# A change to a kernel

A Trainium2 kernel in Tile. Each change is traced through the code before it is run; then its result is given, and at the end why.

## The inputs

The reference program's inputs, by name, type and shape:

~~~text
L0_attn_x: float32 [8, 512, 128]
L0_attn_W_in: float32 [4, 128, 776]
L0_attn_conv_w: float32 [4, 512, 4]
L0_attn_conv_b: float32 [4, 512]
L0_attn_dt_bias: float32 [4, 8]
L0_attn_A_log: float32 [4, 8]
L0_attn_D: float32 [4, 8]
L0_attn_gate_norm_w: float32 [4, 256]
L0_attn_W_out: float32 [4, 256, 128]
L0_attn_block_norm_w: float32 [4, 128]
L0_attn_final_norm_w: float32 [128]
L0_ffn_norm_weight: float32 [128]
L0_ffn_router_w: float32 [8, 128]
L0_ffn_sw1: float32 [128, 512]
L0_ffn_sb1: float32 [512]
L0_ffn_sw2: float32 [512, 128]
L0_ffn_sb2: float32 [128]
L0_ffn_ew1: float32 [8, 128, 512]
L0_ffn_eb1: float32 [8, 512]
L0_ffn_ew2: float32 [8, 512, 128]
L0_ffn_eb2: float32 [8, 128]
L0_c: float32 [8, 128]
L0_wmod: float32 [128, 768]
~~~

## The kernel

This version passes the check below. Parts that the changes do not touch are left out, as marked.

~~~python
from contextlib import ExitStack
import concourse.bass as bass
import concourse.tile as tile
from concourse import mybir
from concourse._compat import with_exitstack
from concourse.masks import make_identity
F32 = mybir.dt.float32
I32 = mybir.dt.int32
AF = mybir.ActivationFunctionType
ALU = mybir.AluOpType
AX = mybir.AxisListType
PSUM = bass.MemoryType.PSUM
P = 128
Q = 128
HD = 32
# ... lines 16 to 21 stand in the diff
    0.333190968,
    -0.248429818,
    0.191060051,
# ... lines 25 to 57 left out
):
    nc = tc.nc
    B, L, DM = x.shape
    NL, _, NPROJ = W_in.shape
    DI = W_out.shape[1]
    NH = D.shape[1]
    E, _, FH = ew1.shape
    NC = L // Q
    NB = DI // P
    NX = NB + 2
    KT = conv_w.shape[2]
    HB = P // HD
    FK = FH // P
# ... lines 71 to 74 left out
    NT = (2 * T + E * (TT - 1)) // TT
    RW = DM + 2
    const = ctx.enter_context(tc.tile_pool(name="const", bufs=1))
    stay = ctx.enter_context(tc.tile_pool(name="stay", bufs=B // 2))
    small = ctx.enter_context(tc.tile_pool(name="small", bufs=4))
    norm = ctx.enter_context(tc.tile_pool(name="norm", bufs=4))
    into = ctx.enter_context(tc.tile_pool(name="into", bufs=3))
# ... lines 82 to 108 left out
    mhalf = const.tile([P, 2 * NC], F32, name="mhalf")
# ... lines 110 to 112 left out
    scb = const.tile([P, B, P], F32, name="scb")
# ... lines 114 to 145 left out
    def layernorm_mod(xt, scale, shift, ht, name, on_pool):
        st = small.tile([P, NC, 6], F32, tag="st", name=f"st{name}")
        mv = small.tile([P, NC, 2], F32, tag="mv", name=f"mv{name}")
        rs = small.tile([P, NC], F32, tag="rs", name=f"rs{name}")
# ... lines 150 to 175 left out
    def rms_transposed(b, eps, wcol, name, bank, pool, on_pool=False):
        ht = hs[b]
        ss = small.tile([P, NC], F32, tag="ss", name=f"ss{name}")
        squares(ht, ss)
        yield
        rs = small.tile([P, NC], F32, tag="rs", name=f"rr{name}")
        rsqrt(rs, ss, 1.0 / DM, eps)
        yield
        hn = norm.tile([P, NC, DM], F32, tag="hn", name=f"hn{name}")
# ... lines 185 to 190 left out
        pt = bank(f"pt{name}")
# ... lines 192 to 196 left out
    hTs, hp, xp, xs = {}, {}, {}, {}
    G2 = 2 * NC
    fp = ctx.enter_context(tc.tile_pool(name="fp", bufs=1))
    fx = ctx.enter_context(tc.tile_pool(name="fx", bufs=B // 2))
    frow = ctx.enter_context(tc.tile_pool(name="frow", bufs=2))
    f2 = ctx.enter_context(tc.tile_pool(name="f2", bufs=2))
    lists = ctx.enter_context(tc.tile_pool(name="lists", bufs=1, space=bass.MemoryType.DRAM))
    rwT = fp.tile([P, E], F32, name="rwT")
    b1 = fp.tile([P, E1, FK], F32, name="b1")
# ... lines 206 to 211 left out
    taken = [fp.tile([P, E], F32, name="taken0")]
    xg = lists.tile([E * ER + TT, RW], F32, name="xg")
    yg = lists.tile([2 * T + NT * TT, DM], F32, name="yg")
    mods = lists.tile([B, 4, DM], F32, name="mods")
# ... lines 216 to 228 left out
    def prepare_experts(pool):
# ... lines 230 to 232 left out
        mod, mag = (pool.tile([P, NH, Q], F32, tag="dV", name=n)[:, :4, :DM] for n in ("mod", "mag"))
# ... lines 234 to 238 left out
        nc.gpsimd.iota(rank, pattern=[[-1, E]], base=E, channel_multiplier=0, **exact)
        nc.gpsimd.iota(base, pattern=[[ER, E]], base=0, channel_multiplier=0, **exact)
        yield
        nc.vector.tensor_scalar_max(mag[:B, :2, :], mag[:B, :2, :], 0.25)
        for k in range(2):
            nc.vector.scalar_tensor_tensor(
                mod[:B, 3 * k, :], mag[:B, 2 + k, :], -1.0, mag[:B, k, :], ALU.add, ALU.mult
            )
        nc.gpsimd.tensor_sub(below, upto, ident)
        nc.gpsimd.iota(tok, pattern=[[L, 2], [1, NC]], base=0, channel_multiplier=NC, **exact)
# ... lines 249 to 251 left out
        nc.sync.dma_start(mods, mod[:B])
        yield
        with nc.allow_non_contiguous_dma(reason="small parameters, laid out once"):
            nc.sync.dma_start(rwT, router_w.rearrange("e d -> d e"))
            nc.sync.dma_start(b1[:, :E, :], eb1.rearrange("e (k p) -> p e k", p=P))
            nc.sync.dma_start(b1[:, E, :], sb1.rearrange("(k p) -> p k", p=P))
# ... lines 258 to 264 stand in the diff
        for d in dims:
# ... lines 266 to 274 stand in the diff
        for _ in range(3):
            nc.vector.tensor_mul(t, y, y)
            nc.vector.scalar_tensor_tensor(t, t, -0.5, v, ALU.mult, ALU.mult)
            nc.vector.scalar_tensor_tensor(y, t, 1.5, y, ALU.add, ALU.mult)
# ... lines 279 to 300 stand in the diff
            nc.sync.dma_start(
                md[-1].rearrange("p k d -> p (k d)"), mods[b].rearrange("k d -> (k d)").partition_broadcast(P)
# ... lines 303 to 315 stand in the diff
        mv = small.tile([P, G2, 2], F32, tag="pmv", name=f"mvF{g}")[:, :n]
        for i in range(len(seqs)):
            yield one("DVE", 1.3), (), None
            st = small.tile([P, NC, 6], F32, tag="st", name=f"stF{g}_{i}")
            for s in range(NC):
# ... lines 321 to 330 stand in the diff
            if j % 2 == 0:
                yield one("ACT", 0.85), (), None
            nc.scalar.activation(
                h[:, j, :], xt[:, j, :], AF.Identity, bias=off[:, j : j + 1], scale=rs[:, j : j + 1]
# ... lines 335 to 350 stand in the diff
            if j % 2 == 0:
                yield one("ACT", 0.75), (), None
# ... lines 353 to 366 stand in the diff
                pr[:, j * E : (j + 1) * E],
                hTx[b0 + j // NC][:, j % NC * P : (j % NC + 1) * P],
                rwT,
# ... lines 370 to 372 left out
        def t3(tag):
            return f2.tile([P, G2, E], F32, tag=tag, name=f"{tag}{g}")[:, :n]
        def t2(tag):
            return f2.tile([P, G2], F32, tag=tag, name=f"{tag}{g}")[:, :n]
# ... lines 377 to 382 stand in the diff
        rk = rank.unsqueeze(1).to_broadcast([P, n, E])
        nc.vector.tensor_scalar_add(p, p, 1.0)
        nc.vector.reciprocal(p, p)
# ... lines 386 to 394 left out
        yield one("DVE", 1.8), (), None
        rest = t3("rest")
        nc.vector.scalar_tensor_tensor(rest, oh1, -2.0, p, ALU.mult, ALU.add)
# ... lines 398 to 404 stand in the diff
        while w < n:
            dst = t3(f"sum{w}")
            nc.vector.tensor_copy(dst[:, :w, :], src[:, :w, :])
            nc.vector.tensor_add(dst[:, w:, :], src[:, w:, :], src[:, : n - w, :])
            src, w = dst, 2 * w
# ... lines 410 to 419 stand in the diff
        for c, w in enumerate((m1, m2)):
            nc.vector.tensor_mul(rows[c][:, :, DM], w, den)
        pos = rest
        nc.vector.tensor_add(
            pos, pp[:, :m].rearrange("p (s e) -> p s e", e=E), base.unsqueeze(1).to_broadcast([P, n, E])
        )
        for c, oh in enumerate((oh1, oh2)):
            nc.vector.tensor_mul(oh, oh, pos)
            ix = frow.tile([P, G2], mybir.dt.uint32, tag=f"ix{c}", name=f"ix{c}_{g}")[:, :n]
            at = t2(f"at{c}")
            nc.vector.tensor_reduce(at, oh, AX.X, ALU.add)
            nc.vector.tensor_copy(ix, at)
            for j in range(n):
                scatters.append((g, rows[c][:, j, :], ix[:, j : j + 1]))
    scatters = []
    def send():
        for g, seqs in enumerate(sets):
            for k in range(2 * NC * len(seqs)):
                last = k == 2 * NC * len(seqs) - 1
                yield one("POOL", 1.27), (("sorted", g),), ("sent", g) if last else None
                of, row, ix = scatters.pop(0)
                assert of == g
                scatter(xg, row, ix, "rows")
    def scatter(to, of, ix, group):
        i = nc.gpsimd.indirect_dma_start(
            out=to, out_offset=bass.IndirectOffsetOnAxis(ap=ix, axis=0), in_=of, in_offset=None
        )
# ... lines 447 to 453 stand in the diff
    def pbank(name):
        pool, tag = psP, "p"
        if spare:
            pool, tag = spare[0]
            spare.append(spare.pop(0))
        return pool.tile([P, 512], F32, tag=tag, name=name)
# ... lines 460 to 496 stand in the diff
        ahead = carve("scb", E, ER // TT)
# ... lines 498 to 506 stand in the diff
        )
        c = carve("wm", E)
        nc.vector.tensor_reduce(c, full, AX.X, ALU.add)
        ends = carve("wm", E)
        nc.vector.tensor_copy(ends, c)
        for e in range(1, E):
            nc.vector.tensor_add(ends[:, e : e + 1], ends[:, e - 1 : e], c[:, e : e + 1])
        starts = carve("wm", E)
        nc.vector.tensor_sub(starts, ends, c)
        def wide(v):
            return v.unsqueeze(1).to_broadcast([P, NT, E])
        yield one("DVE", 4.5), (), None
        mine, past = carve("scb", NT, E), carve("wm", NT, E)
# ... lines 520 to 522 left out
        at, ex, row = (carve("wm", NT) for _ in range(3))
        nc.vector.tensor_reduce(ex, past, AX.X, ALU.add)
        nc.vector.tensor_tensor(past, tiles, wide(starts), ALU.subtract)
        nc.vector.tensor_mul(past, past, mine)
        nc.vector.tensor_reduce(at, past, AX.X, ALU.add)
        nc.vector.tensor_scalar_mul(row, ex, float(ER))
        nc.vector.scalar_tensor_tensor(row, at, float(TT), row, ALU.mult, ALU.add)
        nc.vector.tensor_scalar_min(ex, ex, float(E - 1))
        tab["to"] = to = fp.tile([P, 2, NT], mybir.dt.int32, name="to")
        nc.vector.tensor_copy(to[:1, 0, :], ex[:1])
        nc.vector.tensor_copy(to[:1, 1, :], row[:1])
        tab["b1"] = bs = carve("wm", NT, FK)
        for k in range(FK):
            yield one("DVE", 1.1), (), None
            nc.vector.tensor_mul(past, mine, wide(b1[:, :E, k]))
# ... lines 538 to 543 stand in the diff
        for of, lag, serial, gives in streams:
            due.update(gives)
            heads.append(dict(of=of, lag=lag, serial=serial, at=0.0))
            advance(heads[-1])
        while True:
            best = None
# ... lines 550 to 557 stand in the diff
                    best = start + h["lag"], start, h
# ... lines 559 to 565 stand in the diff
            if gives is not None:
                when[gives] = at
                due.discard(gives)
# ... lines 569 to 571 left out
        assert all(h["next"] is None for h in heads)
    with ExitStack() as actx:
        wp = actx.enter_context(tc.tile_pool(name="wp", bufs=2))
        htp = actx.enter_context(tc.tile_pool(name="htp", bufs=4))
        szp = actx.enter_context(tc.tile_pool(name="szp", bufs=4))
        grp = actx.enter_context(tc.tile_pool(name="grp", bufs=3))
        wk = actx.enter_context(tc.tile_pool(name="wk", bufs=2))
        w3 = actx.enter_context(tc.tile_pool(name="w3", bufs=3))
        df = actx.enter_context(tc.tile_pool(name="df", bufs=6))
        rows = actx.enter_context(tc.tile_pool(name="rows", bufs=3, space=bass.MemoryType.DRAM))
        psX = actx.enter_context(tc.tile_pool(name="psX", bufs=1, space=PSUM))
        psY = actx.enter_context(tc.tile_pool(name="psY", bufs=2, space=PSUM))
        psO = actx.enter_context(tc.tile_pool(name="psO", bufs=2, space=PSUM))
        U = NL * B
        NI = U * NC
        n = NC * NH
# ... lines 588 to 594 stand in the diff
            nc.sync.dma_start(Wi[l], W_in[l])
            Wo[l] = wp.tile([P, NB, DM], F32, tag="Wo", name=f"Wo{l}")
# ... lines 597 to 602 left out
        def load_x(b):
            if b % 2 == 0:
                xp[b // 2] = fx.tile([P, 2, NC, DM], F32, tag="x", name=f"x{b}")
                hp[b // 2] = stay.tile([P, 2, NC, DM], F32, tag="h", name=f"h{b}")
            xs[b] = xp[b // 2][:, b % 2]
            nc.sync.dma_start(xs[b], x[b].rearrange("(s p) d -> p s d", p=P))
        def enter(b):
            xt = xs[b]
            yield
            pm = pbank(f"pmA{b}")
            nc.tensor.matmul(pm[:, : 2 * DM], scb[:, b, :], wm[:, : 2 * DM], start=True, stop=True)
            md = into.tile([P, 2, DM], F32, tag="md", name=f"mdA{b}")
# ... lines 615 to 621 left out
        def renorm_squares(u):
            ss[u] = small.tile([P, NC], F32, tag="ss", name=f"ss_{u}")
            squares(hs[u % B], ss[u])
        def renorm_rate(u):
            rss[u] = small.tile([P, NC], F32, tag="rs", name=f"rr_{u}")
            rsqrt(rss[u], ss.pop(u), 1.0 / DM, 1e-5)
        def renorm_scale(u):
            hns[u] = norm.tile([P, NC, DM], F32, tag="hn", name=f"hn_{u}")
            rs = rss.pop(u)
            for s in range(NC):
                nc.scalar.activation(hns[u][:, s, :], hs[u % B][:, s, :], AF.Copy, scale=rs[:, s : s + 1])
        def renorm_turn(u):
            l = u // B + 1
            hn = hns.pop(u)
            pt = pbank(f"pt_{u}")
# ... lines 637 to 645 left out
        def project_z(v, k):
            l = v // B
            pz[v, k] = pbank(f"pz{v}_{k}")
            nc.tensor.matmul(pz[v, k][:, :L], Wi[l][:, k * P : (k + 1) * P], hT[v], start=True, stop=True)
        def conv_first(v, k):
            l = v // B
            if k == 0:
                xbc[v] = xbp.tile([P, NX, L], F32, tag="xbc", name=f"xbc{v}")
            nc.scalar.activation(
# ... lines 655 to 657 left out
                bias=cbias[:, l, k : k + 1],
                scale=cw[:, l, k, KT - 1 : KT],
# ... lines 660 to 670 left out
        def silu(v, half):
            if half == 0:
                sz[v] = szp.tile([P, NB, L], F32, tag="sz", name=f"sz{v}")
            ks = slice(half * NX // 2, (half + 1) * NX // 2)
            nc.scalar.activation(xbc[v][:, ks, :], xbc[v][:, ks, :], AF.Silu)
            nc.scalar.activation(sz[v][:, half, :], pz.pop((v, half))[:, :L], AF.Silu)
# ... lines 677 to 735 left out
        def sums_a(g):
            m = GROUP * n
            a = aa.pop(g)
            pcs[g] = pc = pbank(f"pc{g}")
            nc.tensor.matmul(pc[:, :m], upto, a, start=True, stop=True)
            nc.tensor.matmul(pc[:, m : 2 * m], ones, a, start=True, stop=True)
            nc.tensor.matmul(pc[:m, 2 * m : 2 * m + Q], a, upto, start=True, stop=True)
        def sums_b(g):
            m = GROUP * n
            pc = pcs.pop(g)
            cums[g] = grp.tile([P, m], F32, tag="cum", name=f"cum{g}")
            nc.vector.tensor_copy(cums[g], pc[:, :m])
            edec[g] = ed = grp.tile([P, 2, m], F32, tag="edec", name=f"edec{g}")
            nc.vector.tensor_tensor(ed[:, 0, :], pc[:, m : 2 * m], cums[g], ALU.subtract)
            ct = wk.tile([P, 2, Q], F32, tag="ct", name=f"ct{g}")
            nc.scalar.copy(ct[:m, 0, :], pc[:m, 2 * m : 2 * m + Q])
            nc.scalar.activation(ct[:m, 1, :], pc[:m, 2 * m : 2 * m + Q], AF.Exp)
            nc.scalar.activation(ed[:, 1, :], pc[:, m : 2 * m], AF.Exp)
# ... lines 754 to 759 stand in the diff
            g, bi = divmod(u, GROUP)
            return u, s, g, bi * n + s * NH
        def decay_rows(i):
            u, s, g, h0 = where(i)
            dV[i] = df.tile([P, NH, Q], F32, tag="dV", name=f"dV{i}")
            nc.sync.dma_start(dV[i], crow[g][0, h0 : h0 + NH, :].partition_broadcast(P))
            if s == 1:
                ecum[u] = wk.tile([P, NB, NC - 1, Q], F32, tag="ecum", name=f"ecum{u}")
                for k in range(NB):
                    for j in range(HB):
                        r0 = h0 + k * HB + j
                        nc.sync.dma_start(
# ... lines 772 to 783 stand in the diff
            nc.gpsimd.affine_select(
                out=dV[i],
                in_=dV[i],
                pattern=[[0, NH], [1, Q]],
                compare_op=ALU.is_ge,
                fill=-1e30,
                base=0,
# ... lines 791 to 797 stand in the diff
        def ptx(i):
            if i not in px3:
                px3[i] = psX.tile([P, 512], F32, tag="x", name=f"ptx{i}")
            return px3[i]
        def transposes(i):
            u, s, g, h0 = where(i)
            t = item_slice(i)
            w = DI if s == NC - 1 else DI + P
            pt = ptx(i)
# ... lines 807 to 814 stand in the diff
            w = 2 if s < NC - 1 else 1
            xds[i] = w3.tile([P, 2, NH, HD], F32, tag="xd", name=f"xd{i}")
            nc.gpsimd.tensor_mul(
                xds[i][:, :w],
                xv.unsqueeze(1).to_broadcast([P, w, NH, HD]),
                dts[g][:, :w, h0 : h0 + NH].unsqueeze(3).to_broadcast([P, w, NH, HD]),
            )
        def gram(i):
            u, s, g, h0 = where(i)
            t = item_slice(i)
            pg[i] = ptx(i + 1)[:, DI + P :]
            nc.tensor.matmul(pg[i], xbc[u][:, NB, t], xbc[u][:, NB + 1, t], start=True, stop=True)
        def mix(i):
            Ms[i] = dV.pop(i)
            nc.vector.tensor_mul(Ms[i], Ms[i], pg.pop(i).unsqueeze(1).to_broadcast([P, NH, Q]))
        def state_out(i):
            u, s, g, h0 = where(i)
# ... lines 832 to 853 left out
        def state_decay(i):
            u, s, g, h0 = where(i)
# ... lines 856 to 864 left out
        def state_next(i):
            u, s, g, h0 = where(i)
# ... lines 867 to 875 left out
        def chunk_out(i):
            u, s, g, h0 = where(i)
# ... lines 878 to 899 left out
        def gate(i):
            u, s, g, h0 = where(i)
            gs[i] = wk.tile([P, NB, Q], F32, tag="g", name=f"g{i}")
            nc.vector.tensor_mul(gs[i], py.pop(i)[:, :NB, :], sz[u][:, :, item_slice(i)])
        def square(i):
            sqs[i] = wk.tile([P, NB, Q], F32, tag="sq", name=f"sq{i}")
            nc.scalar.activation(sqs[i], gs[i], AF.Square)
        def project_out(i):
            l = i // NC // B
            g, sq = gs.pop(i), sqs.pop(i)
            c = i % 2
            if c == 0:
                po[i // 2] = psO.tile([P, 512], F32, tag="o", name=f"po{i}")
                last_po[:] = [po[i // 2]]
            pp = po[i // 2]
            for k in range(NB):
                nc.tensor.matmul(
                    pp[:, 2 * DM + c : 2 * DM + c + 1], sq[:, k, :], ones[:, 0:1], start=(k == 0), stop=(k == NB - 1)
                )
            for k in range(NB):
                nc.tensor.matmul(
                    pp[:, c * DM : (c + 1) * DM], g[:, k, :], Wo[l][:, k, :], start=(k == 0), stop=(k == NB - 1)
                )
        def out_scale(i):
# ... lines 924 to 931 stand in the diff
                for c in range(2):
                    b, s = i // NC % B, i % NC - 1 + c
                    nc.vector.scalar_tensor_tensor(
                        hs[b][:, s, :], pp[:, c * DM : (c + 1) * DM], rs[:, c : c + 1], hs[b][:, s, :], ALU.mult, ALU.add
                    )
        def item(i):
            return 0 <= i < NI
        def unit(v):
            return 0 <= v < U
        first = B // GROUP
        stages = (
            ("exp", 4, 5, softplus_exp),
            ("log", 5, None, softplus_log_a),
            ("log", 7, None, softplus_log_b),
            ("sums", 9, 9, sums_a),
            ("rows", 9, 9, sums_b),
# ... lines 948 to 969 left out
        for t in range(-NC * LEAD - EARLY, TAIL):
# ... lines 971 to 1017 left out
            if item(t):
                mix(t)
# ... lines 1020 to 1023 left out
            if item(t - 1):
                gate(t - 1)
                square(t - 1)
            if item(t - 2):
                project_out(t - 2)
            if j == 3 and v + 1 >= B and unit(v + 1):
                project_dt(v + 1, True)
            if item(t + 1):
# ... lines 1032 to 1037 stand in the diff
            if s == 0 and later(u - 2):
                renorm_rate(u - 2)
            if unit(vc):
# ... lines 1041 to 1046 stand in the diff
                px.pop((vc, jc))
            for key in list(gens):
                if not step(gens[key]):
# ... lines 1050 to 1052 left out
            stage("sums", p)
# ... lines 1054 to 1056 left out
            for kind in ("exp", "log", "end", "rows"):
                stage(kind, p)
            if unit(v):
                project_x(v, j)
                conv_first(v, j)
            if j in (1, 2) and unit(v - 1):
# ... lines 1063 to 1070 stand in the diff
                dst = w12[k] if k == 0 else w12[k].rearrange("p (k o) -> p k o", o=DM)
                nc.sync.dma_start(dst, w)
# ... lines 1073 to 1090 stand in the diff
                    lambda: state_out(t),
                    (("xd", t), ("st", t - 1), ("gate", t - 2)),
                    ("py", t),
                )
            if item(t - 1):
                piece(one("PE", 1.1), lambda: chunk_out(t - 1), (("mix", t - 1), ("st", t - 1)), ("out", t - 1))
            if item(t):
                piece(one("POOL", 0.6), lambda: state_decay(t), (("st", t - 1),), ("decay", t))
            if item(t + 1):
                piece(one("POOL", 1.05), lambda: weigh(t + 1), (("xT", t + 1),), ("xd", t + 1))
            if item(t):
                piece(one("DVE", 1.15), lambda: mix(t), (("exp", t), ("gram", t)), ("mix", t))
            if item(t - 3):
                piece(one("DVE", 0.55 * (t % 2 == 0)), lambda: out_add(t - 3), (("rate", t - 3),), ("add", t - 3))
            if item(t):
                piece(
                    one("DVE", 0.43 * (s > 0) + 0.42 * (0 < s < NC - 1)),
                    lambda: state_next(t),
                    (("py", t), ("decay", t)),
# ... lines 1110 to 1130 stand in the diff
                )
# ... lines 1132 to 1165 stand in the diff
            arrange(streams)
    fc = ctx.enter_context(tc.tile_pool(name="fc", bufs=1))
    fh = ctx.enter_context(tc.tile_pool(name="fh", bufs=2))
    fw3 = ctx.enter_context(tc.tile_pool(name="fw3", bufs=4))
    psT = ctx.enter_context(tc.tile_pool(name="psT", bufs=2, space=PSUM))
    psD = ctx.enter_context(tc.tile_pool(name="psD", bufs=3, space=PSUM))
    banks.append(lambda name: psD.tile([P, 512], F32, tag="d", name=name))
    gbs = {}
    fgb = ctx.enter_context(tc.tile_pool(name="fgb", bufs=B))
    def fold(b):
        gbs[b] = fgb.tile([P, DM], F32, tag="gb", name=f"gb{b}")
        nc.sync.dma_start(gbs[b], mods[b, 3].partition_broadcast(P))
        yield
        nc.vector.tensor_add(accs[b], accs[b], b2.unsqueeze(1).to_broadcast([P, NC, DM]))
        yield
        nc.vector.tensor_mul(accs[b], accs[b], gbs[b].unsqueeze(1).to_broadcast([P, NC, DM]))
        yield
        nc.vector.tensor_add(xs[b], xs[b], accs[b])
    xts, w1x, w2x, b2x, rows_in, hds = {}, {}, {}, {}, {}, {}
# ... lines 1185 to 1195 left out
            rows_in[j] = fw3.tile([P, 2, RW], F32, tag="rows", name=f"rows{j}")
            nc.sync.dma_start(rows_in[j], xg[bass.ds(r, TT), :].rearrange("(p s) w -> p s w", s=2))
        return rest
    def turn(j):
        pt = psT.tile([P, 2, P], F32, tag="t", name=f"pt{j}")
# ... lines 1201 to 1204 left out
    def hidden(j):
        hds[j] = hd = fh.tile([P, FK, TT], F32, tag="hd", name=f"hd{j}")
        xt, w1 = xts.pop(j), w1x.pop(j)
        for half in range(2):
            ph = pbank(f"ph{j}_{half}").rearrange("p (k t) -> p k t", t=TT)
# ... lines 1210 to 1212 left out
            for i, k in enumerate(ks):
                bias = tab["b1"][:, j, k : k + 1]
# ... lines 1215 to 1218 left out
    def combine(j):
        hd, w2, rows = hds.pop(j), w2x.pop(j), rows_in.pop(j)
# ... lines 1221 to 1236 left out
    with tc.manual_schedule(engines=ordered):
# ... lines 1238 to 1255 left out
        for b in range(B):
            both = xbp.tile([P, NX, L], F32, tag="xbc", name=f"y{b}") if b % 2 == 0 else both
# ... lines 1258 to 1299 left out
def kernel(**inputs):
# ... lines 1301 to 1307 left out
    for name in _INS:
        a = _np.ascontiguousarray(inputs[name])
        arrays[f"in_{name}_dram"] = a
        args.append(
            nc.dram_tensor(f"in_{name}_dram", a.shape, _mybir.dt.from_np(a.dtype), kind="ExternalInput").ap()
        )
    shape = inputs["L0_attn_x"].shape
    args.append(nc.dram_tensor("out_0_dram", shape, _mybir.dt.float32, kind="ExternalOutput").ap())
# ... lines 1316 to 1319 left out
~~~

## The check

Each version is built for the chip and then run in the instruction-level simulator with its race detector on. The run must end, and the outputs must be finite and agree with the reference within bounds. A version can fail by a data race, a semaphore race, a deadlock, NaN or inf, wrong values, a read of memory that it has not written, or a refusal by the build. The simulator fills memory that was never written with NaN and refuses most reads of bytes that still belong to an earlier tile. Tile gives a tile its slot at its first write; tiles of one tag take their slots in the order in which the code first writes them, while other ready work may be reordered; a deadlock over slots is found when the kernel is built.

## Change 1, to the kernel above

~~~diff
--- before.py
+++ after.py
@@ -16,6 +16,7 @@
 GROUP = 2
 TT = 256
 LEAD = 4
+XB = 5
 LOG1P = (
     0.99999997,
     -0.499994931,
@@ -258,7 +259,7 @@
         nc.sync.dma_start(b2, sb2.partition_broadcast(P))
         yield
     hTx, banks = {}, []
-    sets = [(b, b + 1) for b in range(0, B - 2, 2)] + [(b,) for b in range(B - 2, B)]
+    sets = [(b, b + 1) for b in range(0, B, 2)]
     scratch = {"scb": scb.rearrange("p b q -> p (b q)"), "wm": wm}
     def carve(name, *dims):
         n = 1
@@ -266,9 +267,12 @@
             n *= d
         v, scratch[name] = scratch[name][:, :n], scratch[name][:, n:]
         return v if len(dims) == 1 else v.rearrange("p (a b) -> p a b", b=dims[1])
-    def power(v, name):
+    def power(v, name, on_pool):
         n = v.shape[1]
         y = small.tile([P, G2], F32, tag="py", name=f"py{name}")[:, :n]
+        if on_pool:
+            nc.gpsimd.tensor_tensor(y, v, mhalf[:, :n], ALU.pow)
+            return y
         t = small.tile([P, G2], F32, tag="pt", name=f"pt{name}")[:, :n]
         nc.vector.tensor_single_scalar(t.bitcast(I32), v.bitcast(I32), 1, ALU.arith_shift_right)
         nc.vector.tensor_scalar(y.bitcast(I32), t.bitcast(I32), -1, 0x5F3759DF, ALU.mult, ALU.add)
@@ -279,22 +283,24 @@
         return y
     def one(engine, cost):
         return ((engine, cost),)
-    def mean_squares(h, eps, name):
+    def mean_squares(h, eps, name, on_pool):
         n = h.shape[1]
         ss = small.tile([P, G2], F32, tag="pss", name=f"pss{name}")[:, :n]
         for j in range(n):
             if j % 2 == 0:
                 yield one("ACT", 0.8), (), None
             nc.scalar.activation(unread, h[:, j, :], AF.Square, accum_out=ss[:, j : j + 1])
-        yield one("DVE", 1.7), (), None
+        yield one("DVE", 0.2), (), None
         v = small.tile([P, G2], F32, tag="pv", name=f"pv{name}")[:, :n]
         nc.vector.tensor_scalar(v, ss, 1.0 / DM, eps, ALU.mult, ALU.add)
-        return power(v, name)
+        yield one("POOL" if on_pool else "DVE", 1.7), (), None
+        return power(v, name, on_pool)
     def rejoin(g):
-        seqs = sets[g]
+        seqs, on_pool = sets[g], g >= 2
         b0, n = seqs[0], len(seqs) * NC
         parts = [slice(i * NC, (i + 1) * NC) for i in range(len(seqs))]
-        yield one("SP", 0.1), (("add", (NL - 1) * B * NC + seqs[-1] * NC + NC - 1),), None
+        done = ("add", (NL - 1) * B * NC + seqs[-1] * NC + NC - 1)
+        yield one("SP", 0.1), ((done, ("mods", g - 2)) if g > 1 else (done,)), None
         md = []
         for b in seqs:
             md.append(norm.tile([P, NC, DM], F32, tag="hn", name=f"md{b}"))
@@ -303,13 +309,14 @@
             )
         mine = slice(b0 % 2 * NC, b0 % 2 * NC + n)
         h, xt = (v[b0 // 2].rearrange("p b s d -> p (b s) d")[:, mine] for v in (hp, xp))
-        rs = yield from mean_squares(h, 1e-5, f"F{g}")
+        rs = yield from mean_squares(h, 1e-5, f"F{g}", on_pool)
         for j in range(n):
             if j % 2 == 0:
-                yield one("DVE", 0.8), (), None
-            nc.vector.scalar_tensor_tensor(
-                h[:, j, :], h[:, j, :], rs[:, j : j + 1], md[j // NC][:, 0, :], ALU.mult, ALU.mult
-            )
+                yield one("ACT", 0.75), (), None
+            nc.scalar.activation(h[:, j, :], h[:, j, :], AF.Copy, scale=rs[:, j : j + 1])
+        for i, t in enumerate(parts):
+            yield one("DVE", 0.95), (), None
+            nc.vector.tensor_mul(h[:, t, :], h[:, t, :], md[i][:, 0, :].unsqueeze(1).to_broadcast([P, NC, DM]))
         for t in parts:
             yield one("DVE", 0.75), (), None
             nc.vector.tensor_add(xt[:, t, :], xt[:, t, :], h[:, t, :])
@@ -321,10 +328,12 @@
                 nc.vector.bn_stats(st[:, s, :], xt[:, i * NC + s, :])
             for s in range(NC):
                 nc.vector.bn_aggr(mv[:, i * NC + s, :], st[:, s, :])
-        yield one("DVE", 1.9), (), None
+        yield one("DVE", 0.2), (), None
         v = small.tile([P, G2], F32, tag="pv", name=f"pvL{g}")[:, :n]
         nc.vector.tensor_scalar_add(v, mv[:, :, 1], 1e-5)
-        rs = power(v, f"L{g}")
+        yield one("POOL" if on_pool else "DVE", 1.7), (), None
+        rs = power(v, f"L{g}", on_pool)
+        yield one("DVE", 0.2), (), None
         off = small.tile([P, G2], F32, tag="poff", name=f"off{g}")[:, :n]
         nc.vector.scalar_tensor_tensor(off, mv[:, :, 0], -1.0, rs, ALU.mult, ALU.mult)
         for j in range(n):
@@ -335,16 +344,12 @@
             )
         for i, t in enumerate(parts):
             for k in (2, 1):
-                yield one("DVE", 0.9), (), None
+                yield one("DVE", 0.9), (), (("mods", g) if (i, k) == (len(parts) - 1, 1) else None)
                 m = md[i][:, k, :].unsqueeze(1).to_broadcast([P, NC, DM])
                 nc.vector.tensor_tensor(h[:, t, :], h[:, t, :], m, ALU.mult if k == 2 else ALU.add)
-        rs = yield from mean_squares(h, 1e-8, f"G{g}")
-        yield one("ACT", 0.4), ((("sent", g - 2),) if n == G2 else ()), None
-        if n == G2:
-            rows = [frow.tile([P, G2, RW], F32, tag=f"row{c}", name=f"row{c}_{g}") for c in range(2)]
-        else:
-            both = xbp.tile([P, NX, L], F32, tag="xbc", name=f"rows{g}").rearrange("p k l -> p (k l)")
-            rows = [both[:, c * n * RW : (c + 1) * n * RW].rearrange("p (j w) -> p j w", w=RW) for c in range(2)]
+        rs = yield from mean_squares(h, 1e-8, f"G{g}", on_pool)
+        yield one("ACT", 0.4), (("sent", g - 2),), None
+        rows = [frow.tile([P, G2, RW], F32, tag=f"row{c}", name=f"row{c}_{g}") for c in range(2)]
         for c in range(2):
             nc.scalar.activation(rows[c][:, :, DM + 1], tok[:, :n], AF.Copy, bias=float(c * T + b0 * L))
         for j in range(n):
@@ -353,14 +358,16 @@
             nc.scalar.activation(rows[0][:, j, :DM], h[:, j, :], AF.Copy, scale=rs[:, j : j + 1])
         for i, b in enumerate(seqs):
             t = parts[i]
-            yield (("PE", 0.5), ("ACT", 0.7)), (), None
+            yield one("PE", 0.5), (), None, ("pt", b), None
             pt = banks[-1](f"ptF{b}")
             for s in range(NC):
                 nc.tensor.transpose(pt[:, s * P : (s + 1) * P], rows[0][:, i * NC + s, :DM], ident)
-            nc.vector.tensor_copy(rows[1][:, t, :DM], rows[0][:, t, :DM])
+            yield one("ACT", 0.7), (), None, None, ("pt", b)
             hTx[b] = h[:, t, :].rearrange("p s d -> p (s d)")
             nc.scalar.activation(hTx[b], pt[:, :L], AF.Copy, scale=nw)
-        yield (("PE", 0.25 * n), ("ACT", 0.25)), (), ("routed", g)
+            yield one("DVE", 0.75), (), None
+            nc.vector.tensor_copy(rows[1][:, t, :DM], rows[0][:, t, :DM])
+        yield one("PE", 0.25 * n), (), ("routed", g), ("pr", g), None
         pr = banks[-1](f"pr{g}")
         for j in range(n):
             nc.tensor.matmul(
@@ -377,6 +384,7 @@
         def wide(col):
             return col.unsqueeze(2).to_broadcast([P, n, E])
         m = n * E
+        yield one("ACT", 0.25), (), None, None, ("pr", g)
         p = t3("prob")
         nc.scalar.activation(p.rearrange("p s e -> p (s e)"), pr[:, :m], AF.Exp, scale=-1.0)
         yield one("DVE", 2.2), (), None
@@ -398,7 +406,7 @@
         m2, oh2 = first_largest(rest, 2)
         mx, before = t3("mx"), t3("before")
         nc.vector.tensor_add(mx, oh1, oh2)
-        yield (("DVE", 2.5), ("PE", 0.5)), ((("taken", g),) if g else ()), ("taken", g + 1)
+        yield one("DVE", 2.5), ((("taken", g),) if g else ()), ("taken", g + 1)
         nc.vector.tensor_copy(before[:, 0, :], taken[g])
         nc.vector.tensor_copy(before[:, 1:, :], mx[:, : n - 1, :])
         src, w = before, 1
@@ -410,10 +418,11 @@
         before = src
         taken.append(fp.tile([P, E], F32, name=f"taken{g + 1}"))
         nc.vector.tensor_add(taken[g + 1], before[:, n - 1, :], mx[:, n - 1, :])
+        yield one("PE", 0.5), (), None, ("pos", g), None
         pp = banks[-1](f"pos{g}")
         nc.tensor.matmul(pp[:, :m], below, mx.rearrange("p s e -> p (s e)"), start=True, stop=False)
         nc.tensor.matmul(pp[:, :m], ones, before.rearrange("p s e -> p (s e)"), start=False, stop=True)
-        yield one("DVE", 2.6), (), ("sorted", g)
+        yield one("DVE", 2.6), (), ("sorted", g), None, ("pos", g)
         den = t2("den")
         nc.vector.scalar_tensor_tensor(den, m1, 1e-6, m2, ALU.add, ALU.add)
         nc.vector.reciprocal(den, den)
@@ -447,7 +456,7 @@
         tc.declare_no_dep(i.ins, group=group, reason="the rows that they write are distinct")
         tc.add_to_no_dep_group(group, i.ins)
     front = ctx.enter_context(ExitStack())
-    xbp = front.enter_context(tc.tile_pool(name="xbp", bufs=5, side="right"))
+    xbp = front.enter_context(tc.tile_pool(name="xbp", bufs=XB, side="right"))
     psP = front.enter_context(tc.tile_pool(name="psP", bufs=3, space=PSUM))
     wip = front.enter_context(tc.tile_pool(name="wip", bufs=2, side="right"))
     spare = []
@@ -460,37 +469,47 @@
     banks.append(pbank)
     ordered = {*tc.nc.engines} - {mybir.EngineType.Pool}
     accs, w12 = {}, []
-    def shared():
-        hds = {}
-        def first(b):
-            hds[b] = hd = xbp.tile([P, NX, L], F32, tag="xbc", name=f"hds{b}")
-            for k in range(FK):
-                yield (("PE", 0.87), ("ACT", 0.68)), (("routed", home[b]),), ("hidden", b, k)
-                ph = pbank(f"phs{b}_{k}")
+    home = {b: g for g, seqs in enumerate(sets) for b in seqs}
+    hds, phs, pes = {}, {}, {}
+    def shared_products():
+        for b in range(B + 1):
+            for k in range(FK if b < B else 0):
+                yield one("PE", 0.87), (("routed", home[b]),), ("ph", b, k), ("ph", b, k), None
+                phs[b, k] = ph = pbank(f"phs{b}_{k}")
                 nc.tensor.matmul(ph[:, :L], w12[0][:, k * P : (k + 1) * P], hTx[b], start=True, stop=True)
-                nc.scalar.activation(hd[:, k, :], ph[:, :L], AF.Relu, bias=b1[:, E, k : k + 1])
-        def second(b):
-            hd = hds.pop(b)
-            pe = pbank(f"pes{b}")
-            for s in range(NC):
-                last = s == NC - 1
-                yield (("PE", 0.9),) + ((("ACT", 0.6),) if last else ()), (("hidden", b, FK - 1),), None
+            for s in range(NC if b else 0):
+                yield (
+                    one("PE", 0.9),
+                    (("hidden", b - 1),),
+                    ("pe", b - 1) if s == NC - 1 else None,
+                    ("pe", b - 1) if s == 0 else None,
+                    None,
+                )
+                if s == 0:
+                    hd, pes[b - 1] = hds.pop(b - 1), pbank(f"pes{b - 1}")
                 for k in range(FK):
                     nc.tensor.matmul(
-                        pe[:, s * DM : (s + 1) * DM],
+                        pes[b - 1][:, s * DM : (s + 1) * DM],
                         hd[:, k, s * P : (s + 1) * P],
                         w12[1][:, k * P : (k + 1) * P],
                         start=(k == 0),
                         stop=(k == FK - 1),
                     )
-            accs[b] = hp[b // 2][:, b % 2]
-            nc.scalar.copy(accs[b].rearrange("p s d -> p (s d)"), pe)
-        home = {b: g for g, seqs in enumerate(sets) for b in seqs}
+    def shared_copies():
         for b in range(B + 1):
-            if b < B:
-                yield from first(b)
+            for k in range(FK if b < B else 0):
+                needs = (("ph", b, k),)
+                if k == 0 and b < XB:
+                    needs = (("ph", b, k), ("out", (NL * B - XB + b + 1) * NC - 1))
+                yield one("ACT", 0.69), needs, ("hidden", b) if k == FK - 1 else None, None, ("ph", b, k)
+                if k == 0:
+                    hds[b] = xbp.tile([P, NX, L], F32, tag="xbc", name=f"hds{b}")
+                ph = phs.pop((b, k))
+                nc.scalar.activation(hds[b][:, k, :], ph[:, :L], AF.Relu, bias=b1[:, E, k : k + 1])
             if b:
-                yield from second(b - 1)
+                yield one("ACT", 0.6), (("pe", b - 1),), None, None, ("pe", b - 1)
+                accs[b - 1] = hp[(b - 1) // 2][:, (b - 1) % 2]
+                nc.scalar.copy(accs[b - 1].rearrange("p s d -> p (s d)"), pes.pop(b - 1))
     tab = {}
     def tables():
         yield one("POOL", 1.0), (), None
@@ -498,9 +517,10 @@
         nc.gpsimd.iota(ahead, pattern=[[0, E], [TT, ER // TT]], base=0, channel_multiplier=0, **exact)
         tiles = carve("scb", NT, E)
         nc.gpsimd.iota(tiles, pattern=[[1, NT], [0, E]], base=0, channel_multiplier=0, **exact)
-        yield (("PE", 0.3), ("DVE", 4.0)), (("taken", len(sets)),), None
+        yield one("PE", 0.3), (("taken", len(sets)),), None, "pn", None
         pn = banks[-1]("pn")
         nc.tensor.matmul(pn[:, :E], ones, taken[-1], start=True, stop=True)
+        yield one("DVE", 4.0), (), None, None, "pn"
         full = carve("scb", E, ER // TT)
         nc.vector.tensor_tensor(
             full, pn[:, :E].unsqueeze(2).to_broadcast([P, E, ER // TT]), ahead, ALU.is_gt
@@ -538,6 +558,7 @@
             nc.vector.tensor_reduce(bs[:, :, k], past, AX.X, ALU.add)
     def arrange(streams):
         free, when, due = {}, {}, set()
+        ring, dropped = [], set()
         heads = []
         def advance(h):
             h["next"] = next(h["of"], None)
@@ -550,8 +571,10 @@
             for h in heads:
                 if h["next"] is None:
                     continue
-                chain, needs, _ = h["next"]
+                chain, needs, _, take, _ = (*h["next"], None, None)[:5]
                 if any(k in due for k in needs):
+                    continue
+                if take is not None and len(ring) >= 3 and ring[-3] not in dropped:
                     continue
                 start = max([free.get(chain[0][0], 0.0), h["at"]] + [when.get(k, 0.0) for k in needs])
                 if best is None or start + h["lag"] < best[0]:
@@ -559,7 +582,10 @@
             if best is None:
                 break
             _, at, h = best
-            chain, _, gives = h["next"]
+            chain, _, gives, take, drop = (*h["next"], None, None)[:5]
+            if take is not None:
+                ring.append(take)
+            dropped.add(drop)
             for engine, cost in chain:
                 at = max(at, free.get(engine, 0.0)) + cost
                 free[engine] = at
@@ -588,7 +614,8 @@
         Wi, Wo, dg = {}, {}, {}
         hT, sz, xbc, px, px3, pz = {}, {}, {}, {}, {}, {}
         vs, us, ts, pdt, dts, aa, pcs, cums, edec, crow, ecum = ({} for _ in range(11))
-        ss, rss, hns, last_po = {}, {}, {}, []
+        ss, rss, hns, turned, last_po = {}, {}, {}, {}, []
+        ncum = {}
         dV, Ms, xTs, xds, pg, py, st, gs, sqs, po = ({} for _ in range(10))
         def load_weights(l):
             Wi[l] = wip.tile([P, NPROJ], F32, tag="Wi", name=f"Wi{l}")
@@ -754,6 +781,9 @@
             nc.scalar.activation(ed[:, 0, :], ed[:, 0, :], AF.Exp)
             crow[g] = rows.tile([2, m, Q], F32, tag="crow", name=f"crow{g}")
             nc.sync.dma_start(crow[g].rearrange("k n q -> n k q"), ct[:m])
+            if g >= (U - LEAD) // GROUP:
+                ncum[g] = carve("scb", m)
+                nc.vector.tensor_scalar_mul(ncum[g], cums[g], -1.0)
             nc.gpsimd.tensor_mul(dts[g][:, 1, :], dts[g][:, 0, :], ed[:, 0, :])
         def where(i):
             u, s = divmod(i, NC)
@@ -772,12 +802,15 @@
                             ecum[u][j * HD : (j + 1) * HD, k],
                             crow[g][1, r0 : h0 + n - NH : NH, :].partition_broadcast(HD),
                         )
+        def whole(i):
+            return NH if i < NI - LEAD * NC + 3 else NH // 2
         def decay_diff(i):
             u, s, g, h0 = where(i)
+            w = whole(i)
             nc.gpsimd.tensor_tensor(
-                dV[i],
-                dV[i],
-                cums[g][:, h0 : h0 + NH].unsqueeze(2).to_broadcast([P, NH, Q]),
+                dV[i][:, :w],
+                dV[i][:, :w],
+                cums[g][:, h0 : h0 + w].unsqueeze(2).to_broadcast([P, w, Q]),
                 ALU.subtract,
             )
         def decay_mask(i):
@@ -791,7 +824,11 @@
                 channel_multiplier=-1,
             )
         def decay_exp(i):
-            nc.scalar.activation(dV[i], dV[i], AF.Exp)
+            u, s, g, h0 = where(i)
+            w = whole(i)
+            nc.scalar.activation(dV[i][:, :w], dV[i][:, :w], AF.Exp)
+            for h in range(w, NH):
+                nc.scalar.activation(dV[i][:, h, :], dV[i][:, h, :], AF.Exp, bias=ncum[g][:, h0 + h : h0 + h + 1])
         def item_slice(i):
             s = i % NC
             return slice(s * Q, (s + 1) * Q)
@@ -807,8 +844,11 @@
             px3.pop(i)
             for k in range(w // P):
                 nc.tensor.transpose(pt[:, k * P : (k + 1) * P], xbc[u][:, k, t], ident)
+            turned[i] = pt[:, :w]
+        def transposed(i):
+            pt = turned.pop(i)
             xTs[i] = w3.tile([P, DI + P], F32, tag="xT", name=f"xT{i}")
-            nc.scalar.copy(xTs[i][:, :w], pt[:, :w])
+            nc.scalar.copy(xTs[i][:, : pt.shape[1]], pt)
         def weigh(i):
             u, s, g, h0 = where(i)
             xv = xTs[i][:, :DI].rearrange("p (h d) -> p h d", d=HD)
@@ -924,8 +964,11 @@
             if i % 2:
                 rs = small.tile([P, 2], F32, tag="rg", name=f"rg{i}")
                 nc.vector.tensor_scalar(rs, po[i // 2][:, 2 * DM : 2 * DM + 2], 1.0 / DI, 1e-5, ALU.mult, ALU.add)
+                po[i // 2] = po[i // 2], rs
+        def out_power(i):
+            if i % 2:
+                rs = po[i // 2][1]
                 nc.gpsimd.tensor_tensor(rs, rs, mhalf[:, 0:2], ALU.pow)
-                po[i // 2] = po[i // 2], rs
         def out_add(i):
             if i % 2:
                 pp, rs = po.pop(i // 2)
@@ -1032,6 +1075,7 @@
                 gram(t + 1)
             if item(t + 2):
                 transposes(t + 2)
+                transposed(t + 2)
             if item(t + 3):
                 decay_diff(t + 3)
                 decay_mask(t + 3)
@@ -1041,6 +1085,7 @@
                 conv_tap(vc, jc, 1)
             if item(t - 2):
                 out_scale(t - 2)
+                out_power(t - 2)
             if unit(vc):
                 conv_tap(vc, jc, 2)
                 conv_tap(vc, jc, 3)
@@ -1063,8 +1108,8 @@
                 project_z(v - 1, j - 1)
         last = U - 1
         lanes = {e: [] for e in ("PE", "DVE", "ACT", "POOL")}
-        def piece(chain, fn, needs=(), gives=None):
-            lanes[chain[0][0]].append((chain, needs, gives, fn))
+        def piece(chain, fn, needs=(), gives=None, take=None, drop=None):
+            lanes[chain[0][0]].append((chain, needs, gives, take, drop, fn))
         def expert_weights():
             for k, w in enumerate((sw1, sw2.rearrange("(k p) o -> p k o", p=P))):
                 w12.append(wip.tile([P, NPROJ], F32, tag="Wi", name=f"ws{k}")[:, :FH])
@@ -1073,18 +1118,16 @@
         def taps():
             for d in range(1, KT):
                 conv_tap(last, NX - 1, d)
-        def transposed(i):
-            return (("PE", 0.35), ("ACT", 0.47))
         def tail_slot(t):
             s = t % NC
             if t == TAIL + 3:
-                piece(one("ACT", 2.9), lambda: silu(last, 1), (("pz", 1), ("silu", 0)), ("silu", 1))
+                piece(one("ACT", 2.9), lambda: silu(last, 1), (("pz", 1), ("silu", 0)), ("silu", 1), None, ("pz", 1))
             if item(t + 4):
                 piece(one("ACT", 0.0), lambda: decay_rows(t + 4), (), ("dV", t + 4))
             if item(t + 2):
-                piece(one("ACT", 1.06), lambda: decay_exp(t + 2), (("diff", t + 2),), ("exp", t + 2))
+                piece(one("ACT", 0.53 + 1.57), lambda: decay_exp(t + 2), (("diff", t + 2),), ("exp", t + 2))
             if t == TAIL + 2:
-                piece(one("ACT", 2.9), lambda: silu(last, 0), (("pz", 0), ("taps", 0)), ("silu", 0))
+                piece(one("ACT", 2.9), lambda: silu(last, 0), (("pz", 0), ("taps", 0)), ("silu", 0), None, ("pz", 0))
             if item(t):
                 piece(
                     one("PE", 0.44 * (s > 0) + 0.43 * (s < NC - 1)),
@@ -1110,21 +1153,23 @@
                     ("st", t),
                 )
             if item(t - 1):
-                piece(
-                    (("DVE", 0.42), ("ACT", 0.42)),
-                    lambda: (gate(t - 1), square(t - 1)),
-                    (("out", t - 1),),
-                    ("gate", t - 1),
-                )
+                piece(one("DVE", 0.42), lambda: gate(t - 1), (("out", t - 1),), ("gate", t - 1))
+                piece(one("ACT", 0.42), lambda: square(t - 1), (("gate", t - 1),), ("sq", t - 1))
             if item(t - 2):
-                piece(one("PE", 1.05), lambda: project_out(t - 2), (("gate", t - 2),), ("po", t - 2))
+                piece(one("PE", 1.05), lambda: project_out(t - 2), (("sq", t - 2),), ("po", t - 2))
             if item(t + 1):
                 piece(one("PE", 0.22), lambda: gram(t + 1), (("mix", t),), ("gram", t + 1))
             if item(t + 2):
-                piece(transposed(t + 2), lambda: transposes(t + 2), (("xT", t + 1), ("silu", 1) if t + 2 >= last * NC else ("mix", t)), ("xT", t + 2))
+                piece(
+                    one("PE", 0.35),
+                    lambda: transposes(t + 2),
+                    (("xT", t + 1), ("silu", 1) if t + 2 >= last * NC else ("mix", t)),
+                    ("turn", t + 2),
+                )
+                piece(one("ACT", 0.47), lambda: transposed(t + 2), (("turn", t + 2),), ("xT", t + 2))
             if item(t + 3):
                 piece(
-                    one("POOL", 2.96),
+                    one("POOL", 2.14),
                     lambda: (decay_diff(t + 3), decay_mask(t + 3)),
                     (("dV", t + 3), ("rows", 0) if t + 3 >= (last - 1) * NC else ("exp", t)),
                     ("diff", t + 3),
@@ -1132,34 +1177,33 @@
             if t == TAIL:
                 piece(one("DVE", 2.3), taps, (), ("taps", 0))
             if item(t - 2):
-                piece(
-                    (("DVE", 0.15), ("POOL", 0.7)) if t % 2 else one("DVE", 0.0),
-                    lambda: out_scale(t - 2),
-                    (("po", t - 2),),
-                    ("rate", t - 2),
-                )
+                late = 1 if t % 2 else 0
+                piece(one("DVE", 0.15 * late), lambda: out_scale(t - 2), (("po", t - 2),), ("scale", t - 2))
+                piece(one("POOL", 0.7 * late), lambda: out_power(t - 2), (("scale", t - 2),), ("rate", t - 2))
             if t == TAIL:
                 piece(one("DVE", 0.7), lambda: softplus_end(last // GROUP), (), ("dt", 0))
             if t == TAIL + 1:
-                piece(one("PE", 0.4), lambda: sums_a(last // GROUP), (("dt", 0),), ("sums", 0))
-                piece((("DVE", 0.4), ("ACT", 1.0)), lambda: sums_b(last // GROUP), (("sums", 0),), ("rows", 0))
+                piece(one("PE", 0.4), lambda: sums_a(last // GROUP), (("dt", 0),), ("sums", 0), "pc", None)
+                piece(one("ACT", 1.4), lambda: sums_b(last // GROUP), (("sums", 0),), ("rows", 0), None, "pc")
             if t in (TAIL + 1, TAIL + 2):
                 k = t - TAIL - 1
-                piece(one("PE", 0.86), lambda: project_z(last, k), (), ("pz", k))
+                piece(one("PE", 0.86), lambda: project_z(last, k), (), ("pz", k), ("pz", k), None)
             if t == TAIL + 4:
                 piece(one("ACT", 0.0), expert_weights, (("pz", 1),), ("weights", 0))
         def lane(pieces):
-            for chain, needs, _, fn in pieces:
-                yield chain, needs, _
+            for *head, fn in pieces:
+                yield tuple(head)
                 fn()
         for t in range(TAIL, NI + 4):
             tail_slot(t)
         streams = [(lane(v), 0.0, False, [x[2] for x in v if x[2]]) for v in lanes.values()]
         for g in range(len(sets)):
             gives = [("routed", g), ("taken", g + 1), ("sorted", g)]
-            streams.append((rejoin(g), 1.0 + 0.2 * g, True, gives))
-        streams.append((send(), 1.3, False, [("sent", g) for g in range(len(sets))]))
-        streams.append((shared(), 2.0, False, [("hidden", b, k) for b in range(B) for k in range(FK)]))
+            streams.append((rejoin(g), 0.3 + 0.1 * g, True, gives + [("mods", g)]))
+        streams.append((send(), 1.0, False, [("sent", g) for g in range(len(sets))]))
+        streams.append((shared_products(), 1.0, False, [(k, b) for k in ("pe",) for b in range(B)]))
+        streams[-1][3].extend(("ph", b, k) for b in range(B) for k in range(FK))
+        streams.append((shared_copies(), 0.6, False, [("hidden", b) for b in range(B)]))
         streams.append((tables(), 0.5, True, []))
         fixed.close()
         with tc.manual_schedule(engines=ordered):
~~~

### Trace

1. The hunks, in order.
- `XB = 5`, later `bufs=XB` of `xbp`: value unchanged.
- `sets`: all pairs, so n = G2 always.
- `power`, `mean_squares`: Pool `ALU.pow` branch on `mhalf[:, :n]`; tags py, pv.
- `rejoin` head: `on_pool = g >= 2`; md loads (tag hn) need `("mods", g - 2)`.
- RMS scale: in-place ScalarE copy on h, then VectorE multiply by `md[i][:, 0, :]`.
- rows come from `frow` only; take/drop keys on ptF, pr, pos, pn.
- `shared` split into `shared_products` and `shared_copies`; tags p, xbc.
- `arrange`: `ring`, `dropped`.
- `ncum` carved from scb in `sums_b`.
- `whole`, `decay_diff`, `decay_exp`: half the heads take the cumulative sum as bias.
- `transposed` and `out_power` split off; tail pieces split; lags changed.

2. Sizes. `pt[:, :L]` lies in a 512-column bank and `mods[b]` fills a `[P, NC, DM]` tile, which with the input shapes gives L = 512, NC = 4, DM = 128, G2 = 8. `ptx(...)[:, DI + P :]` as a 128-column gram gives DI = 256, NH = 8, n = 32, m = GROUP * n = 64. ER and TAIL are left out.

3. Is Pool `pow` legal? Operands y, v and mhalf are SBUF; mhalf is `[P, 2 * NC]` = 8 columns, n = 8. It is the instruction form of `nc.gpsimd.tensor_tensor(rs, rs, mhalf[:, 0:2], ALU.pow)`, with v = variance + eps positive. The writer of mhalf is left out; its declared width matches. In `out_power`, rs is an SBUF tile written by VectorE in `out_scale`, and Pool touches no PSUM. Tag pt is not allocated on this branch, which only lowers demand.

4. Does the RMS split keep values? Old: (h * rs) * md0. New: ScalarE h * rs, VectorE times md0, per part, with `md[i]` matching `j // NC`. Same product, same bytes, both engines inside the tile dependencies.

5. Which items are halved? With U = NL * B, NI = 4U, `whole` returns 4 for i >= 4U - 13, that is from unit U - 4, s = 3. `ncum` exists for g >= (U - 4) // 2; unit U - 4 has g = (U - 4) // 2. Every halved item therefore has a key. Is it written before the read? `decay_rows(i)` reads `crow[g]`, made in the same `sums_b`, and precedes `decay_diff` and `decay_exp`. For the last group, diff pieces need `("rows", 0)` and exp pieces need `("diff", ...)`. The first read follows the write.

6. Are the halved values right? Heads 4 to 7 skip the subtraction; `decay_mask` still covers all of `dV[i]`, filling -1e30. Then exp(dV + (-cums[g][:, h0 + h])) equals the old exp(dV - cums); masked entries give exp(-1e30 - cum) = 0. Bias index `h0 + h` matches the column the old broadcast gave head h; the last is 32 + 24 + 7 = 63 < 64. The Trainium skill, ScalarE: Activation LUTs, gives func(scale * in + bias) with a per-partition pointer bias, so the operand is legal.

7. Is scb free and large enough? Two groups carve 2 x 64 = 128 columns besides `ahead`, `tiles`, `full`, `mine`. The total B * 128 against E, ER, NT cannot be formed from the printed lines. The first carve overwrites `scb[:, 0, :64]`, read by the matmul in `enter(0)`, traced near the start; the write comes later in trace order on the same tile, so it is a tracked write after read. Carves are disjoint slices.

8. Does the ring guard psP? `bufs=3`. A take is refused until `ring[-3]` is dropped, so the n-th allocation is traced after the read of allocation n - 3. Trips: pc, pz0, pz1 are taken; the fourth take needs pc dropped by the `sums_b` piece; the fifth needs `silu(last, 0)`. Each take-yield allocates exactly one bank and first writes it in that piece. `pes` is taken at s = 0, written through s = 3, dropped at the ScalarE copy. The pieces allocate nothing else from `pbank` in the printed lines; banks left live by the main loop and the filling of `spare` are left out.

9. Can `arrange` stall, tripping `assert all(h["next"] is None ...)`? Every drop must be reachable without a further take.
- ptF, pr, pos, pn: the drop is the next yield of the same stream, with no needs.
- pz1: PE lane order is pc, pz0, pz1. `silu 1` needs `silu 0`, which needs taps; `transposes` needing `("silu", 1)` at t = TAIL + 2 comes before `project_z(last, 1)` in that slot only if t + 2 >= last * NC; that condition stood before, so TAIL keeps it false.
- pe(b - 1): taken after all ph(b, k); s = 1 to 3 take nothing; copies reach the pe copy after dropping ph(b, *).
- ph(b, 0), b < 5: the drop needs `("out", (U - 4 + b) * 4 - 1)`, so up to three ph banks stay held. For b = 4 that is out(NI - 1). The lanes take nothing after TAIL + 2, and ph(0, 0) needs `("routed", 0)`, behind the add of unit U - B + 1. Lane pieces need no key from rejoin or shared. If ph banks filled the ring before pz1, out could stall; routed(0) lies behind a long rejoin chain while pz1 is an early PE piece without needs. Closed for the usual greedy order.

10. Tag xbc, 5 slots. `hds[b]` is the allocation 5 after `xbc[U - 5 + b]`, whose last item is (U - 5 + b + 1) * 4 - 1, the very key needed. For b >= 5 it follows `hds[b - 5]`, whose matmuls precede ph(b, 0) in `shared_products`. Removing the rows tiles from this tag makes the count exact.

11. Tag hn, 4 slots. Each set takes 2; set g waits for `("mods", g - 2)`, given at the last read of `md[-1]`. At most sets g - 1 and g are live: 4 tiles. Set g - 1 is not forced ahead of g for g = 3 against 2, but its done key is earlier and its lag smaller.

12. Tags in `frow` (2), `f2` (2), `small` (4). rows of set g need `("sent", g - 2)`; for g = 0, 1 the key is not in `due`. All f2 tiles follow that gate, so two sets at most hold them. With hn admitting two sets, py and pv have at most two live per set: within 4. `scatters` order follows the `taken` chain and `("sorted", g)`; an inversion of the sorted pieces is possible only if set g + 1 overtakes through its PE piece, and set g has the smaller lag and earlier `at`.

13. Tag x in psX, 1 slot, and px3. `transposes(i)` pops `px3[i]`, the copy follows on the ACT lane. `gram(i)` writes `ptx(i + 1)` and needs mix(i - 1); it sits on PE after `transposes(i)`. Is the copy xT(i) traced before? On the ordered engines the copy waits only on turn(i); ahead of it on ACT stand exp and square pieces, needing diff and gate of the same or earlier items, none behind gram(i). No cycle forms. Copy and mix share a bank on two engines; the Trainium skill, PSUM — Partial Sum Buffer, calls that a collision, and both accesses are to one tile, whose same-bank pairs Tile serializes.

14. The move of the `rows[1]` copy behind the ScalarE copy changes no data: it reads `rows[0]`, complete by then. `hTx[b]` overwrites h part i only after all `rows[0]` reads of h. The weights `w12` are traced at TAIL + 4, before routed(0) as in the gate on `home[b]`; no key enforces it, timing does.

15. Weighing. No fault is certain. Possible, in order: an overfull scb carve (refusal by the build), a slot cycle on psP or hn from the new greedy order. The riskiest new access is the bias read `ncum[g][:, h0 + h : h0 + h + 1]`, closed by `if g >= (U - LEAD) // GROUP`, which covers every item `whole` halves. The forecast is a pass.

Verdict before the run: it passes the check (chance of passing: 62 in 100).

### Result

The version passed the check.

## Why change 1 passed

A near version deadlocked:

~~~text
DeadlockException: Deadlock detected!
Tile md4_8733 (needed by I-8734, InstDMACopy from kernel.py::305) is waiting for a slot of tag 'hn' of pool 'norm' (bufs=4); all of that tag's slots are held by md0_8115, md1_8117, md2_8283, md3_8285.
If the tiles on a line above must be live at the same time, raise bufs= for their tag or give some of them another tag.
  line 1355, in kernel: with _tile.TileContext(nc) as tc:
~~~

From that version to this one:

~~~diff
--- before.py
+++ after.py
@@ -17,4 +17,5 @@
 TT = 256
 LEAD = 4
+XB = 5
 LOG1P = (
     0.99999997,
@@ -299,5 +300,6 @@
         b0, n = seqs[0], len(seqs) * NC
         parts = [slice(i * NC, (i + 1) * NC) for i in range(len(seqs))]
-        yield one("SP", 0.1), (("add", (NL - 1) * B * NC + seqs[-1] * NC + NC - 1),), None
+        done = ("add", (NL - 1) * B * NC + seqs[-1] * NC + NC - 1)
+        yield one("SP", 0.1), ((done, ("mods", g - 2)) if g > 1 else (done,)), None
         md = []
         for b in seqs:
@@ -343,5 +345,5 @@
         for i, t in enumerate(parts):
             for k in (2, 1):
-                yield one("DVE", 0.9), (), None
+                yield one("DVE", 0.9), (), (("mods", g) if (i, k) == (len(parts) - 1, 1) else None)
                 m = md[i][:, k, :].unsqueeze(1).to_broadcast([P, NC, DM])
                 nc.vector.tensor_tensor(h[:, t, :], h[:, t, :], m, ALU.mult if k == 2 else ALU.add)
@@ -455,5 +457,5 @@
         tc.add_to_no_dep_group(group, i.ins)
     front = ctx.enter_context(ExitStack())
-    xbp = front.enter_context(tc.tile_pool(name="xbp", bufs=5, side="right"))
+    xbp = front.enter_context(tc.tile_pool(name="xbp", bufs=XB, side="right"))
     psP = front.enter_context(tc.tile_pool(name="psP", bufs=3, space=PSUM))
     wip = front.enter_context(tc.tile_pool(name="wip", bufs=2, side="right"))
@@ -497,5 +499,8 @@
         for b in range(B + 1):
             for k in range(FK if b < B else 0):
-                yield one("ACT", 0.69), (("ph", b, k),), ("hidden", b) if k == FK - 1 else None, None, ("ph", b, k)
+                needs = (("ph", b, k),)
+                if k == 0 and b < XB:
+                    needs = (("ph", b, k), ("out", (NL * B - XB + b + 1) * NC - 1))
+                yield one("ACT", 0.69), needs, ("hidden", b) if k == FK - 1 else None, None, ("ph", b, k)
                 if k == 0:
                     hds[b] = xbp.tile([P, NX, L], F32, tag="xbc", name=f"hds{b}")
@@ -1195,5 +1200,5 @@
         for g in range(len(sets)):
             gives = [("routed", g), ("taken", g + 1), ("sorted", g)]
-            streams.append((rejoin(g), 0.3 + 0.1 * g, True, gives))
+            streams.append((rejoin(g), 0.3 + 0.1 * g, True, gives + [("mods", g)]))
         streams.append((send(), 1.0, False, [("sent", g) for g in range(len(sets))]))
         streams.append((shared_products(), 1.0, False, [(k, b) for k in ("pe",) for b in range(B)]))
~~~

The tightest place is tag `hn` of `norm`, `bufs=4`. With `sets` all pairs, each `rejoin` loads one `md` tile per sequence, two per set, and holds them until the `for k in (2, 1)` loop. Two sets fill the tag.

The rule comes from the code and the message: a third set gets a slot only after the readers of an earlier set have run. `(done, ("mods", g - 2)) if g > 1` makes set g wait for set g - 2. The key is given on the piece `(len(parts) - 1, 1)`, the last read of its `md`, and `gives + [("mods", g)]` puts it in `due`. Keys not in `due` do not block.

The near version needed only the `add` key. Its message shows `md4_8733`, the first load of set 2, waiting while md0 to md3 (sets 0 and 1) hold all four slots. The message does not print the rest of the cycle. Likely the load was traced early on the ordered SP queue under `tc.manual_schedule`, ahead of work that those readers need. The build found it, so no program reached a chip. The diff also adds a second gate, the `("out", ...)` need before `hds[b]` on tag `xbc`; the message does not name that tag, and no run shows the two gates apart.

The kernel before the change had the same load without this gate; likely its larger lags, `1.0 + 0.2 * g`, and other piece costs kept it later (that cause was not tested). The pass settles nothing about the chip.

The trace in hindsight. Step 11 decided it: four `hn` slots, two per set, gate `("mods", g - 2)`.

Step 12 is false in taking "hn admitting two sets" as the bound on the sets that hold `py` and `pv`. `md` is released before `mean_squares(h, 1e-8, ...)`, so a third set can enter while an earlier one still allocates `py` and `pv`; hn does not bound them at two sets.

Steps 2, 3, 7, 8, 9, 13 and 14 rested on left-out lines, inferred sizes or greedy timing. Step 13 lists only exp and square pieces ahead of the copy on ACT; `silu`, `sums_b` and the ACT pieces of `rejoin` and `shared_copies` go to the same ordered queue, and no key places the copy `xT(i)` before `gram(i)`. The pass settles, for these shapes, the scb space, the `mhalf` writer, the psP ring, the `scatters` order and the early `w12` load.

To carry over. When a change alters lags or grouping in a hand-ordered schedule, count for each pool tag the tiles per stream against `bufs`. Where neither the ring nor the order within a stream places the allocation that reuses a slot behind the old tile's last read, check whether it needs a key given at that read, and that such a key is listed among the stream's gives.
